# Expert-routing stage rebalanced: decode, softmax weights and index split move from VectorE to GpSimd, with one-hot building split and TensorE work reordered

A Trainium2 kernel in raw Bass, reviewed for correctness before it was run.

## The reference

~~~python
import numpy as np
import jax
import jax.numpy as jnp
def _softmax(x, axis=-1):
    return jax.nn.softmax(x, axis=axis)
def _gelu(x):
    return jax.nn.gelu(x, approximate=True)
def _silu(x):
    return jax.nn.silu(x)
def _sigmoid(x):
    return jax.nn.sigmoid(x)
def _layernorm(x, axis=-1, eps=1e-05):
    m = jnp.mean(x, axis=axis, keepdims=True)
    v = jnp.var(x, axis=axis, keepdims=True)
    return (x - m) / jnp.sqrt(v + eps)
def _scatter_add(tgt, idx, src, axis=0):
    return tgt.at[idx].add(src)
def _segment_sum(src, seg, n):
    return jax.ops.segment_sum(src, seg, n)
kernel_name = 'mk_seq_preln_d1_jaxref_r4_4c0f5b'
def setup_inputs(seed: int=0):
    np.random.seed(seed)
    _w = jnp.asarray
    def _L0_attn_setup():
        import jax, jax.numpy as jnp
        import numpy as np
        B, N, E, H = (2, 512, 256, 16)
        D = E // H
        EPS = 1e-05
        SCALE = D ** (-0.5)
        STD = 0.02
        key = jax.random.key(seed)
        ks = jax.random.split(key, 10)
        rn = lambda k, shape: jax.random.normal(k, shape, dtype=jnp.float32)
        x = rn(ks[0], (B, N, E))
        Wq = rn(ks[1], (E, E)) * STD
        Wk = rn(ks[2], (E, E)) * STD
        Wv = rn(ks[3], (E, E)) * STD
        Wo = rn(ks[4], (E, E)) * STD
        Wf1 = rn(ks[5], (E, D)) * STD
        Wf2 = rn(ks[6], (D, E)) * STD
        Wg1 = rn(ks[7], (E, D)) * STD
        Wg2 = rn(ks[8], (D, E)) * STD
        norm_weight = jnp.ones((E,), dtype=jnp.float32)
        return dict(x=x, Wq=Wq, Wk=Wk, Wv=Wv, Wo=Wo, Wf1=Wf1, Wf2=Wf2, Wg1=Wg1, Wg2=Wg2, norm_weight=norm_weight)
    _L0_attn_in = _L0_attn_setup()
    def _L0_ffn_setup():
        import jax, jax.numpy as jnp
        import numpy as np
        H = 8
        KD = 128
        TOPK = 8
        NUM_KEYS = 64
        N_EXPERTS = NUM_KEYS * NUM_KEYS
        N_DIM = 256
        BN_EPS = 1e-05
        def gelu_new(x):
            c = jnp.sqrt(jnp.asarray(2.0 / jnp.pi, x.dtype))
            return 0.5 * x * (1.0 + jnp.tanh(c * (x + 0.044715 * x * x * x)))
        key = jax.random.key(seed)
        ks = jax.random.split(key, 5)
        b, s = (2, 256)
        x = jax.random.normal(ks[0], (b, s, N_DIM), dtype=jnp.float32)
        w_q = jax.random.normal(ks[1], (N_DIM, 2 * H * KD), dtype=jnp.float32) * 0.02
        bn_gamma = jnp.ones((2 * H * KD,), dtype=jnp.float32)
        bn_beta = jnp.zeros((2 * H * KD,), dtype=jnp.float32)
        keys = jax.random.normal(ks[2], (H, NUM_KEYS, 2, KD), dtype=jnp.float32) * 0.02
        down_embed = jax.random.normal(ks[3], (N_EXPERTS, N_DIM), dtype=jnp.float32) * 0.02
        up_embed = jax.random.normal(ks[4], (N_EXPERTS, N_DIM), dtype=jnp.float32) * 0.02
        return {'x': x, 'w_q': w_q, 'bn_gamma': bn_gamma, 'bn_beta': bn_beta, 'keys': keys, 'down_embed': down_embed, 'up_embed': up_embed}
    _L0_ffn_in = _L0_ffn_setup()
    _d = {'L0_attn_x': _L0_attn_in['x'], 'L0_attn_Wq': _L0_attn_in['Wq'], 'L0_attn_Wk': _L0_attn_in['Wk'], 'L0_attn_Wv': _L0_attn_in['Wv'], 'L0_attn_Wo': _L0_attn_in['Wo'], 'L0_attn_Wf1': _L0_attn_in['Wf1'], 'L0_attn_Wf2': _L0_attn_in['Wf2'], 'L0_attn_Wg1': _L0_attn_in['Wg1'], 'L0_attn_Wg2': _L0_attn_in['Wg2'], 'L0_attn_norm_weight': _L0_attn_in['norm_weight'], 'L0_ffn_w_q': _L0_ffn_in['w_q'], 'L0_ffn_bn_gamma': _L0_ffn_in['bn_gamma'], 'L0_ffn_bn_beta': _L0_ffn_in['bn_beta'], 'L0_ffn_keys': _L0_ffn_in['keys'], 'L0_ffn_down_embed': _L0_ffn_in['down_embed'], 'L0_ffn_up_embed': _L0_ffn_in['up_embed']}
    _x0 = _d['L0_attn_x']
    _d['L0_attn_x'] = jax.random.normal(jax.random.fold_in(jax.random.key(seed), 1), (2, 4096, 256), dtype=_x0.dtype)
    del _x0
    return _d
def reference(L0_attn_x, L0_attn_Wq, L0_attn_Wk, L0_attn_Wv, L0_attn_Wo, L0_attn_Wf1, L0_attn_Wf2, L0_attn_Wg1, L0_attn_Wg2, L0_attn_norm_weight, L0_ffn_w_q, L0_ffn_bn_gamma, L0_ffn_bn_beta, L0_ffn_keys, L0_ffn_down_embed, L0_ffn_up_embed):
    def _L0_attn_ref(x, Wq, Wk, Wv, Wo, Wf1, Wf2, Wg1, Wg2, norm_weight):
        import jax, jax.numpy as jnp
        import numpy as np
        B, N, E, H = (2, 512, 256, 16)
        D = E // H
        EPS = 1e-05
        SCALE = D ** (-0.5)
        STD = 0.02
        b, n, e = x.shape
        q = jax.nn.silu(x @ Wq).reshape(b, n, H, D)
        k = jax.nn.silu(x @ Wk).reshape(b, n, H, D)
        v = (x @ Wv).reshape(b, n, H, D)
        f = jax.nn.sigmoid(x @ Wf1 @ Wf2).reshape(b, n, H, D)
        def step(S, qkvf):
            qt, kt, vt, ft = qkvf
            S = ft[..., :, None] * S + kt[..., :, None] * vt[..., None, :]
            ot = jnp.einsum('bhk,bhkv->bhv', qt, S)
            return (S, ot)
        S0 = jnp.zeros((b, H, D, D), x.dtype)
        xs = (jnp.moveaxis(q, 1, 0) * SCALE, jnp.moveaxis(k, 1, 0), jnp.moveaxis(v, 1, 0), jnp.moveaxis(f, 1, 0))
        _, o = jax.lax.scan(step, S0, xs)
        o = jnp.moveaxis(o, 0, 1).reshape(b, n, e)
        g = jax.nn.sigmoid(x @ Wg1 @ Wg2)
        og = (o * g).reshape(b, n, H, D)
        og = og * jax.lax.rsqrt(jnp.mean(og * og, axis=-1, keepdims=True) + EPS)
        o = og.reshape(b, n, e) * norm_weight
        return o @ Wo
    def _L0_ffn_ref(x, w_q, bn_gamma, bn_beta, keys, down_embed, up_embed):
        import jax, jax.numpy as jnp
        import numpy as np
        H = 8
        KD = 128
        TOPK = 8
        NUM_KEYS = 64
        N_EXPERTS = NUM_KEYS * NUM_KEYS
        N_DIM = 256
        BN_EPS = 1e-05
        def gelu_new(x):
            c = jnp.sqrt(jnp.asarray(2.0 / jnp.pi, x.dtype))
            return 0.5 * x * (1.0 + jnp.tanh(c * (x + 0.044715 * x * x * x)))
        b, n, d = x.shape
        q = jnp.einsum('bnd,de->bne', x, w_q)
        mean = jnp.mean(q, axis=(0, 1))
        var = jnp.var(q, axis=(0, 1))
        q = (q - mean) * jax.lax.rsqrt(var + BN_EPS) * bn_gamma + bn_beta
        q = q.reshape(b, n, 2, H, KD).transpose(2, 0, 1, 3, 4)
        sim = jnp.einsum('pbnhd,hkpd->pbnhk', q, keys)
        sx, ix = jax.lax.top_k(sim[0], TOPK)
        sy, iy = jax.lax.top_k(sim[1], TOPK)
        all_scores = (sx[..., :, None] + sy[..., None, :]).reshape(b, n, H, TOPK * TOPK)
        all_indices = (ix[..., :, None] * NUM_KEYS + iy[..., None, :]).reshape(b, n, H, TOPK * TOPK)
        scores, pk = jax.lax.top_k(all_scores, TOPK)
        indices = jnp.take_along_axis(all_indices, pk, axis=-1)
        wd = down_embed[indices]
        wu = up_embed[indices]
        h = jnp.einsum('bnd,bnhkd->bnhk', x, wd)
        h = gelu_new(h)
        h = jax.nn.softmax(scores, axis=-1) * h
        out = jnp.einsum('bnhk,bnhkd->bnd', h, wu)
        return out
    x = L0_attn_x
    x = x + _L0_attn_ref(_layernorm(x, axis=-1), L0_attn_Wq, L0_attn_Wk, L0_attn_Wv, L0_attn_Wo, L0_attn_Wf1, L0_attn_Wf2, L0_attn_Wg1, L0_attn_Wg2, L0_attn_norm_weight)
    x = x + _L0_ffn_ref(_layernorm(x, axis=-1), L0_ffn_w_q, L0_ffn_bn_gamma, L0_ffn_bn_beta, L0_ffn_keys, L0_ffn_down_embed, L0_ffn_up_embed)
    return x
_drawn_inputs = setup_inputs
def setup_inputs(seed=0):
    import zlib
    import numpy as np
    out = dict(_drawn_inputs(seed))
    spreads = {'L0_attn_norm_weight': (1.0, 0.2),
     'L0_ffn_bn_gamma': (1.0, 0.6),
     'L0_ffn_bn_beta': (0.0, 0.8)}
    factors = {'L0_attn_Wf1': 8.0,
     'L0_attn_Wf2': 8.0,
     'L0_attn_Wg1': 8.0,
     'L0_attn_Wg2': 8.0,
     'L0_ffn_w_q': 8.0,
     'L0_ffn_keys': 8.0,
     'L0_ffn_down_embed': 8.0,
     'L0_ffn_up_embed': 8.0}
    for name, (base, spread) in spreads.items():
        noise = np.random.default_rng([zlib.crc32(name.encode()), seed]).standard_normal(out[name].shape)
        drawn = base * np.exp(spread * noise) if base else spread * noise
        out[name] = jnp.asarray(drawn.astype(out[name].dtype))
    for name, factor in factors.items():
        out[name] = (out[name] * factor).astype(out[name].dtype)
    return out
~~~

## The kernel before

This version passed the check below.

Parts that the change does not touch are left out, as marked.

~~~python
import concourse.bass as bass
from concourse import mybir
from contextlib import ExitStack
BATCH, SEQ, E = 2, 4096, 256
HEADS, D = 16, 16
P = 128
TOKENS = BATCH * SEQ
EG = E // P
TILE = 512
SUB = TILE // P
STEPS = SEQ // TILE
LN_EPS = 1e-5
FH, KD, TOPK, KEYS = 8, 128, 8, 64
QG = 2 * FH
QC = QG * KD
SIMS = QG * KEYS
EHI, ELO = 128, 32
CAND = 20
XSCALE = 1024.0
PSCALE = 16384.0
GSCALE = 2.0 ** -24
SMALLEST = 2.0 ** -100
SUBTILES = TOKENS // P
f32 = mybir.dt.float32
f16 = mybir.dt.float16
bf16 = mybir.dt.bfloat16
u32 = mybir.dt.uint32
ALU = mybir.AluOpType
ACT = mybir.ActivationFunctionType
AX = mybir.AxisListType
PP_STEPS = 13
QUAD = 32
UNITS = EG * D
NS = 8
NPROD = 4
LAG = 3
def inner(ap, n):
    if len(ap.shape) == 2:
        return ap.rearrange("p (a o) -> p a o", o=1).broadcast_to([ap.shape[0], ap.shape[1], n])
    return ap.rearrange("p a (b o) -> p a b o", o=1).broadcast_to([*ap.shape, n])
def attention(nc, x, wq, wk, wv, wo, wf1, wf2, wg1, wg2, norm_w, c_ident, c_sel, c_red, c_bm, x1_dram, x2t_dram, cacc):
    x_v = x.rearrange("b (ts p) e -> b p ts e", p=P)
    x1_v = x1_dram.rearrange("(b ts p) e -> b p ts e", b=BATCH, p=P)
    x2t_v = x2t_dram.rearrange("m p k t -> p m k t")
    with ExitStack() as ctx:
        def sb(name, shape, dt=f32):
            return ctx.enter_context(nc.sbuf_tensor(name, shape, dt))
        def ps(name, shape):
            return ctx.enter_context(nc.psum_tensor(name, shape, f32))
        def sem(name):
            return ctx.enter_context(nc.semaphore(name))
        ident = sb("ident", [P, P])
        sel_f = sb("sel_f", [3 * QUAD, 4 * P])
        sel = sb("sel", [3 * QUAD, 4, P], bf16)
        red = sb("red", [P, D, P])
        bm = sb("bm", [P, P])
# ... lines 57 to 135 left out
        CARRIES = UNITS // 4
        STACKED = 12 * 16
        def none_before(n):
            return isinstance(n, int) and n == 0
        WLOADS = 13
        def passes(eng, body):
            body(0, True, False)
            with eng.Fori(1, STEPS - 1) as it:
                body(it, False, False)
            body(STEPS - 1, False, True)
        block = ctx.enter_context(nc.Block())
        @block.sync
        def _(sp):
            for dst, src in ((ident[:], c_ident), (sel_f[:], c_sel), (red[:].rearrange("p a b -> p (a b)"), c_red),
                             (bm[:], c_bm)):
                sp.dma_start(dst, src).then_inc(s_wload, 16)
            for dst, src in ((w_q, wq), (w_k, wk), (w_v, wv), (w_o, wo)):
                sp.dma_start(dst[:], src.rearrange("(c p) n -> p c n", p=P)).then_inc(s_wload, 16)
            sp.dma_start(nw[:], norm_w.rearrange("(c p) -> p c", p=P), allow_slow_non_contiguous=True).then_inc(s_wload, 16)
            sp.wait_ge(s_const, 1)
# ... lines 156 to 171 left out
            def stack(n, b):
# ... lines 173 to 175 left out
                for q in range(4):
                    for part in range(3):
                        sp.dma_start(v_s[b][part * QUAD:(part + 1) * QUAD, q], v_p[q * QUAD:(q + 1) * QUAD, part]).then_inc(s_vs, 16)
            load_in(0, 0, 0)
            load_in(1, 0, 1)
# ... lines 181 to 199 left out
        @block.gpsimd
        def _(pool):
            nc.gpsimd.memset(w_low[:], 0.0).then_inc(s_const, 1)
            nc.gpsimd.memset(mhalf[:], -0.5)
            nc.gpsimd.memset(eps[:], LN_EPS)
# ... lines 205 to 207 left out
            nc.gpsimd.memset(x2[:, :, E:E + 1], 1.0)
            pool.drain().then_inc(s_const, 1)
            def head_rstd(n):
                pool.wait_ge(s_var, n + 1)
                nc.gpsimd.tensor_tensor(rstd[:], veps[:], mhalf[:], ALU.pow).then_inc(s_rstd, 1)
            def tail_rstd(n):
                pool.wait_ge(s_var2, n + 1)
                nc.gpsimd.tensor_tensor(rstd2[:], veps2[:], mhalf[:], ALU.pow).then_inc(s_rstd2, 1)
            def heavy(n, b, tail, head):
                for u in range(UNITS):
                    pool.wait_ge(s_scan, n * UNITS + u + 1)
                    if u >= NPROD or not none_before(n):
                        pool.wait_ge(s_red, n * UNITS + u - NPROD + 1)
                    nc.gpsimd.tensor_tensor(prod[:, u % NPROD, :], state[:, u % NS, :], q_s[b][:, u // D, :],
                                            ALU.mult).then_inc(s_prod, 1)
# ... lines 223 to 303 left out
        def _(dve):
# ... lines 305 to 310 left out
            def head_stats(n):
# ... lines 312 to 317 left out
                dve.drain()
                nc.vector.tensor_scalar(veps[:], mv[:, :, 1], LN_EPS, None, ALU.add).then_inc(s_var, 1)
            def head_norm(n):
                dve.wait_ge(s_rstd, n + 1)
# ... lines 322 to 334 left out
            def head_split_rest(n):
                dve.drain()
                nc.vector.tensor_copy(v_p[:, 1], v_r[:])
                dve.drain()
                nc.vector.tensor_tensor(v_p[:, 2], v_r[:], v_p[:, 1], ALU.subtract).then_inc(s_vsplit, 1)
            def tail_gate(n, b, g):
                dve.wait_ge(s_red, n * UNITS + (g + 1) * D)
# ... lines 342 to 346 left out
            def tail_x1(n):
# ... lines 348 to 351 left out
                nc.vector.tensor_tensor(x1[:].rearrange("p s e -> p (s e)"), pm[:].rearrange("p c t -> p (c t)"),
                                        x_res[:].rearrange("p s e -> p (s e)"), ALU.add).then_inc(s_x1, 1)
            def tail_stats(n):
                dve.drain()
# ... lines 356 to 360 left out
                dve.drain()
                nc.vector.tensor_scalar(veps2[:], mv2[:, :, 1], LN_EPS, None, ALU.add).then_inc(s_var2, 1)
            def tail_norm(n):
                dve.wait_ge(s_rstd2, n + 1)
# ... lines 365 to 374 left out
            def tail_cacc(n):
                dve.wait_ge(s_cov, n + 1)
                nc.vector.tensor_tensor(cacc[:], pm[:, :, 0:E + 1], cacc[:], ALU.add).then_inc(s_cacc, 1)
            def kv_mult(n, b, u):
                dve.wait_ge(s_vb, n * UNITS + u + 1)
# ... lines 380 to 382 left out
            def scan(n, b, u):
# ... lines 384 to 387 left out
                nc.vector.tensor_tensor_scan(state[:, u % NS, :], f_s[b][:, u // D, :], kv[:, u % 2, :],
                                             carry[b][:, u:u + 1], ALU.mult, ALU.add).then_inc(s_scan, 1)
            def save_carry(n, b, j):
                dve.wait_ge(s_scan, n * UNITS + 4 * j + 4)
# ... lines 392 to 557 left out
def fold(nc, fw_q, gamma, beta, keys, down, up, c_ident, c_iota, c_iotac, cacc, res):
    m_w, m_c, ones3, ident, down_t, up_s, iota, iotac, scl = res
    with ExitStack() as ctx:
        def sb(name, shape, dt=f32):
            return ctx.enter_context(nc.sbuf_tensor(name, shape, dt))
        def ps(name, shape):
            return ctx.enter_context(nc.psum_tensor(name, shape, f32))
        def sem(name):
            return ctx.enter_context(nc.semaphore(name))
# ... lines 567 to 620 left out
        LOADS = 6
        NKEYT = QG // 8
        NWT = QG // 2
        NDT = EG * ELO // 4
        @block.sync
        def _(sp):
            sp.dma_start(stage[:], down.rearrange("(p l) c -> p l c", l=ELO)).then_inc(s_dn, 16)
            sp.dma_start(ident[:], c_ident).then_inc(s_id, 16)
            sp.dma_start(fq[:], fw_q.rearrange("(c p) n -> p c n", p=P)).then_inc(s_ld, 16)
# ... lines 630 to 634 left out
            sp.wait_ge(s_de, NDT)
            sp.dma_start(stage[:], up.rearrange("(p l) c -> p l c", l=ELO)).then_inc(s_up, 16)
        @block.gpsimd
        def _(pool):
            nc.gpsimd.memset(mh[:], -0.5).then_inc(s_pw, 1)
            pool.wait_ge(s_pw, 1)
            pool.wait_ge(s_v, 3)
            nc.gpsimd.tensor_tensor(s_bn[:], var[:], mh[:], ALU.pow).then_inc(s_pw, 1)
        @block.scalar
        def _(act):
# ... lines 645 to 734 left out
        def _(dve):
# ... lines 736 to 760 left out
            scale(0, stage[:].rearrange("p a b -> p (a b)"))
            nc.vector.tensor_scalar(stage[:], stage[:], scl[:, 0:1], None, ALU.mult).then_inc(s_ds, 1)
            nc.vector.tensor_scalar(mcol[:], cacc[:, :, E], 1.0 / TOKENS, None, ALU.mult).then_inc(s_v, 1)
            for j in range(NKEYT):
                nc.vector.tensor_copy(kt[:, j * 8:j * 8 + 8, :].rearrange("p a b -> p (a b)"), full()[:]).then_inc(s_ev, 1)
            for j in range(NWT):
                nc.vector.tensor_copy(wt[:, j * 2:j * 2 + 2, :].rearrange("p a b -> p (a b)"), full()[:]).then_inc(s_ev, 1)
            for j in range(NDT):
                dve.wait_ge(s_dh, j + 1)
                c, l4 = j % EG, j // EG
                nc.vector.tensor_tensor(down_t[:, 1, c, l4 * 4:l4 * 4 + 4, :].rearrange("p a b -> p (a b)"), bank[2 + j % 2][:],
                                        down_t[:, 0, c, l4 * 4:l4 * 4 + 4, :].rearrange("p a b -> p (a b)"),
                                        ALU.subtract).then_inc(s_dl, 1)
            nc.vector.tensor_copy(mrow[0:1, :], full()[0:1, 0:E]).then_inc(s_ev, 1)
            b = full()
            nc.vector.scalar_tensor_tensor(cc[:], cacc[:, :, 0:E], 1.0 / TOKENS,
                                           b[:, 0:EG * E].rearrange("p (c e) -> p c e", e=E),
                                           ALU.mult, ALU.subtract).then_inc(s_ev, 1)
            dve.drain().then_inc(s_v, 1)
            for j in range(NWT):
                nc.vector.tensor_tensor(yw[:, j % 2].rearrange("p a b -> p (a b)"), full()[:],
                                        wt[:, j * 2:j * 2 + 2, :].rearrange("p a b -> p (a b)"), ALU.mult).then_inc(s_ev, 1)
                dve.drain()
                nc.vector.tensor_reduce(var[:, j * 2:j * 2 + 2], yw[:, j % 2], AX.X, ALU.add)
            dve.drain()
            nc.vector.tensor_scalar(var[:], var[:], 0.0, LN_EPS, ALU.max, ALU.add).then_inc(s_v, 1)
            nc.vector.tensor_copy(mean[:], full()[:, 0:QG]).then_inc(s_ev, 1)
            dve.wait_ge(s_pw, 2)
            nc.vector.tensor_tensor(s_bn[:], s_bn[:], gam[:], ALU.mult)
            dve.drain()
            nc.vector.tensor_tensor(mean[:], mean[:], s_bn[:], ALU.mult)
            nc.vector.tensor_tensor(kts[:], kt[:], inner(s_bn[:], KEYS), ALU.mult)
            dve.drain()
            nc.vector.tensor_tensor(cst[:], bet[:], mean[:], ALU.subtract)
            dve.drain()
            nc.vector.tensor_copy(cst3[:], inner(cst[:], 3))
            dve.drain().then_inc(s_v, 1)
            for j in range(4):
# ... lines 799 to 803 left out
            scale(1, mf[:].rearrange("p a b -> p (a b)"))
            nc.vector.tensor_scalar(mf[:], mf[:], scl[:, 2:3], None, ALU.mult).then_inc(s_ms, 1)
            nc.vector.tensor_scalar(cf[:], cf[:], scl[0:3, 2:3], XSCALE, ALU.mult, ALU.mult)
            dve.drain()
            nc.vector.tensor_copy(c1[:], cf[:])
            dve.drain()
            nc.vector.tensor_tensor(cr[:], cf[:], c1[:], ALU.subtract)
            dve.drain()
            nc.vector.tensor_copy(c2[:], cr[:])
            dve.drain()
            nc.vector.tensor_tensor(c3[:], cr[:], c2[:], ALU.subtract)
            nc.vector.tensor_scalar(m_c[:], c1[:], ident[0:3, 0:1], None, ALU.mult)
            dve.drain()
            nc.vector.scalar_tensor_tensor(m_c[:], c2[:], ident[0:3, 1:2], m_c[:], ALU.mult, ALU.add)
            dve.drain()
            nc.vector.scalar_tensor_tensor(m_c[:], c3[:], ident[0:3, 2:3], m_c[:], ALU.mult, ALU.add)
            nc.vector.memset(ones3[:], 1.0)
            nc.vector.tensor_copy(iota[:].rearrange("p a b -> p (a b)"), io_f[:])
            nc.vector.tensor_copy(iotac[:].rearrange("p a b -> p (a b)"), ioc_f[:])
            dve.wait_ge(s_up, 16)
            scale(2, stage[:].rearrange("p a b -> p (a b)"))
            nc.vector.tensor_scalar(stage[:], stage[:], scl[:, 4:5], None, ALU.mult).then_inc(s_us, 1)
            dve.wait_ge(s_mh, 1)
            nc.vector.tensor_tensor(m_w[:, 1], mf[:], m_w[:, 0], ALU.subtract)
            dve.wait_ge(s_uh, 1)
            nc.vector.tensor_tensor(up_s[:, 1], stage[:], up_s[:, 0], ALU.subtract)
            nc.vector.tensor_scalar(scl[:, 6:7], scl[:, 1:2], 1.0 / XSCALE, None, ALU.mult)
            nc.vector.tensor_scalar(scl[:, 7:8], scl[:, 3:4], 1.0 / XSCALE, None, ALU.mult)
            nc.vector.tensor_scalar(scl[:, 8:9], scl[:, 0:1], GSCALE, None, ALU.mult)
            nc.vector.scalar_tensor_tensor(scl[:, 9:10], scl[:, 1:2], 1.0 / (GSCALE * PSCALE), scl[:, 5:6], ALU.mult, ALU.mult)
def experts(nc, x1_dram, x2t_dram, out, res):
    m_w, m_c, ones3, ident, down_t, up_s, iota, iotac, scl = res
    x1_v = x1_dram.rearrange("(m p) e -> p m e", p=P)
    x2t_v = x2t_dram.rearrange("m p k t -> p m k t")
    with ExitStack() as ctx:
        def sb(name, shape, dt=f32):
            return ctx.enter_context(nc.sbuf_tensor(name, shape, dt))
        def ps(name, shape):
            return ctx.enter_context(nc.psum_tensor(name, shape, f32))
        def sem(name):
            return ctx.enter_context(nc.semaphore(name))
        xt = [sb(f"ext{i}", [P, 2, EG, P], f16) for i in range(2)]
        x1 = [sb(f"ex1{i}", [P, E]) for i in range(2)]
        y = [sb(f"ey{i}", [P, E]) for i in range(2)]
        held = sb("held", [P, 1])
        s8 = sb("s8", [P, QG, TOPK])
        i8 = sb("i8", [P, QG, TOPK], u32)
        ix = sb("ix", [P, FH, TOPK])
        iy = sb("iy", [P, FH, TOPK])
        cand = sb("cand", [P, FH, CAND])
        code = sb("code", [P, FH, CAND])
        top = sb("top", [P, FH, TOPK])
        pos = sb("pos", [P, FH, TOPK], u32)
        posh = sb("posh", [P, FH, TOPK], f16)
        oh = sb("oh", [P, FH, CAND, TOPK], f16)
        ohc = sb("ohc", [P, FH, CAND, TOPK])
        ex = sb("ex", [P, FH, TOPK])
        rs = sb("rs", [P, FH])
        pf = sb("pf", [P, FH * TOPK])
        ph = sb("ph", [P, FH * TOPK], f16)
        ecode = sb("ecode", [P, FH * TOPK])
        ecu = sb("ecu", [P, FH * TOPK], u32)
        ehu = sb("ehu", [P, FH * TOPK], u32)
        elu = sb("elu", [P, FH * TOPK], u32)
        rt = sb("rt", [P, 3, P])
        rtt = sb("rtt", [P, 3, P], f16)
        uh = sb("uh", [P, EHI, P], f16)
        vl = sb("vl", [P, ELO, P], f16)
        gh = [sb(f"gh{i}", [P, ELO, P]) for i in range(2)]
        gp = sb("gp", [P, 2, ELO, P], f16)
        ps_s = ps("ps_s", [P, SIMS])
        ps_h = [ps(f"ps_h{i}", [P, 512]) for i in range(2)]
        ps_a = [ps(f"ps_a{i}", [P, 16, ELO]) for i in range(2)]
        ps_t = ps("ps_t", [P, 512])
        ps_o = ps("ps_o", [P, 512])
        s_xt = [sem(f"e_xt{i}") for i in range(2)]
        s_x1 = [sem(f"e_x1{i}") for i in range(2)]
        s_st = [sem(f"e_st{i}") for i in range(2)]
        s_sim = sem("e_sim")
        s_simu = sem("e_simu")
        s_top = sem("e_top")
        s_exp = sem("e_exp")
        s_oh = sem("e_oh")
        s_ohc = sem("e_ohc")
        s_rt = sem("e_rt")
        s_tr = sem("e_tr")
        s_rtt = sem("e_rtt")
        s_uv = sem("e_uv")
        s_a = sem("e_a")
        s_g = sem("e_g")
        s_h = sem("e_h")
        s_gh = sem("e_gh")
        s_gp = sem("e_gp")
        s_gl = sem("e_gl")
        s_o = sem("e_o")
        s_y = sem("e_y")
        HG = ELO // 4
        AG = P // 16
        def passes(eng, body):
            body(0, True, False)
            with eng.Fori(1, SUBTILES // 2 - 1) as it:
                body(it, False, False)
            body(SUBTILES // 2 - 1, False, True)
        block = ctx.enter_context(nc.Block())
        @block.sync
        def _(sp):
            def load_xt(m, it, i, fresh):
                if not fresh:
                    sp.wait_ge(s_h, (m - 1) * HG)
                sp.dma_start(xt[i][:].rearrange("p a c t -> p (a c t)"), x2t_v[:, bass.ds(m, 1), :, :].rearrange("p m k t -> p (m k t)")).then_inc(s_xt[i], 16)
            def load_x1(m, it, i, fresh):
                if not fresh:
                    sp.wait_ge(s_y, m - 1)
                sp.dma_start(x1[i][:], x1_v[:, bass.ds(m, 1), :].rearrange("p m e -> p (m e)")).then_inc(s_x1[i], 16)
# ... lines 918 to 924 left out
            def body(it, first, last):
                for i in range(2):
                    m = it * 2 + i
                    if not last:
                        load_xt(m + 2, it + 1, i, False)
                    if i == 1 or not first:
                        store(m - 1, it - 1 + i, 1 - i)
                        if i == 0 or not last:
                            load_x1(m + 1, it + i, 1 - i, False)
            passes(sp, body)
            store(SUBTILES - 1, SUBTILES // 2 - 1, 1)
            for i in range(2):
                sp.wait_ge(s_st[i], 16 * (SUBTILES // 2))
        @block.gpsimd
        def _(pool):
            def decode(m):
                pool.wait_ge(s_oh, m + 1)
                nc.gpsimd.tensor_tensor(ohc[:], oh[:], inner(code[:], TOPK), ALU.mult).then_inc(s_ohc, 1)
            def low(m, i):
                for j in range(AG):
                    pool.wait_ge(s_gp, m * AG + j + 1)
                    ts = slice(j * 16, (j + 1) * 16)
                    nc.gpsimd.tensor_tensor(gp[:, 1, :, ts], gh[i][:, :, ts], gp[:, 0, :, ts], ALU.subtract).then_inc(s_gl, 1)
            decode(0)
            decode(1)
            def body(it, first, last):
                for i in range(2):
                    m = it * 2 + i
                    low(m, i)
                    if not last:
                        decode(m + 2)
            passes(pool, body)
        @block.scalar
        def _(act):
            def softmax_exp(m):
                act.wait_ge(s_top, m + 1)
                nc.scalar.activation(ex[:], ex[:], ACT.Exp, scale=scl[:, 7:8]).then_inc(s_exp, 1)
            def turn(m):
                act.wait_ge(s_tr, m + 1)
                nc.scalar.activation(rtt[:].rearrange("p a b -> p (a b)"), ps_t[:, 0:3 * P], ACT.Copy).then_inc(s_rtt, 1)
            def gelu(m, i, fresh):
                if not fresh:
                    act.wait_ge(s_gl, (m - 1) * AG)
                for j in range(HG):
                    act.wait_ge(s_h, m * HG + j + 1)
                    nc.scalar.activation(gh[i][:, 4 * j:4 * j + 4, :].rearrange("p a b -> p (a b)"), ps_h[j % 2][:],
                                         ACT.Gelu_apprx_tanh, scale=scl[:, 6:7]).then_inc(s_gh, 1)
            def high(m, i, fresh, lo, hi):
                if lo == 0 and not fresh:
                    act.wait_ge(s_o, m)
                for j in range(lo, hi):
                    act.wait_ge(s_g, m * AG + j + 1)
                    ts = slice(j * 16, (j + 1) * 16)
                    nc.scalar.activation(gp[:, 0, :, ts], gh[i][:, :, ts], ACT.Copy).then_inc(s_gp, 1)
# ... lines 979 to 982 left out
            def body(it, first, last):
                for i in range(2):
                    m = it * 2 + i
                    high(m, i, first and i == 0, 0, 1)
                    if not (last and i == 1):
                        turn(m + 1)
                    high(m, i, first and i == 0, 1, AG)
                    if not (last and i == 1):
                        gelu(m + 1, 1 - i, first and i == 0)
# ... lines 992 to 995 left out
        def _(pe):
            def sims(m, it, i, fresh):
                pe.wait_ge(s_xt[i], it * 16 + 16)
                if not fresh:
                    pe.wait_ge(s_simu, m)
                for half in range(2):
                    cols = slice(half * 512, (half + 1) * 512)
                    nc.tensor.matmul(ps_s[:, cols], ones3[:], m_c[:, cols], start=True, stop=False)
                    for c in range(EG):
                        nc.tensor.matmul(ps_s[:, cols], xt[i][:, 0, c, :], m_w[:, 0, c, cols], start=False, stop=False)
                        nc.tensor.matmul(ps_s[:, cols], xt[i][:, 0, c, :], m_w[:, 1, c, cols], start=False, stop=False)
                        last = nc.tensor.matmul(ps_s[:, cols], xt[i][:, 1, c, :], m_w[:, 0, c, cols], start=False,
                                                stop=c == EG - 1)
                last.then_inc(s_sim, 1)
            def turn(m):
                pe.wait_ge(s_rt, m + 1)
                for j in range(3):
                    last = nc.tensor.transpose(ps_t[:, j * P:(j + 1) * P], rt[:, j, :], ident[:])
                last.then_inc(s_tr, 1)
            def hidden(m, i):
                for j in range(HG):
                    if not (isinstance(m, int) and m * HG + j < 2):
                        pe.wait_ge(s_gh, m * HG + j - 1)
                    for k in range(4):
                        out_k, l = ps_h[j % 2][:, k * P:(k + 1) * P], 4 * j + k
                        for c in range(EG):
                            nc.tensor.matmul(out_k, down_t[:, 0, c, l, :], xt[i][:, 0, c, :], start=c == 0, stop=False)
                            nc.tensor.matmul(out_k, down_t[:, 0, c, l, :], xt[i][:, 1, c, :], start=False, stop=False)
                            last = nc.tensor.matmul(out_k, down_t[:, 1, c, l, :], xt[i][:, 0, c, :], start=False,
                                                    stop=c == EG - 1)
                    last.then_inc(s_h, 1)
            def weights(m, lo, hi):
                if lo == 0:
                    pe.wait_ge(s_uv, m + 1)
                for j in range(lo, hi):
                    if not (isinstance(m, int) and m * AG + j < 2):
                        pe.wait_ge(s_g, m * AG + j - 1)
                    for t in range(16):
                        last = nc.tensor.matmul(ps_a[j % 2][:, t, :], uh[:, :, j * 16 + t], vl[:, :, j * 16 + t],
                                                start=True, stop=True)
                    last.then_inc(s_a, 1)
            def combine(m, fresh):
                pe.wait_ge(s_gl, m * AG + AG)
                if not fresh:
                    pe.wait_ge(s_y, m)
                for l in range(ELO):
                    nc.tensor.matmul(ps_o[:, 0:E], gp[:, 0, l, :], up_s[:, 0, l, :], start=l == 0, stop=False)
                    nc.tensor.matmul(ps_o[:, 0:E], gp[:, 0, l, :], up_s[:, 1, l, :], start=False, stop=False)
                    last = nc.tensor.matmul(ps_o[:, 0:E], gp[:, 1, l, :], up_s[:, 0, l, :], start=False, stop=l == ELO - 1)
                last.then_inc(s_o, 1)
            sims(0, 0, 0, True)
            hidden(0, 0)
            sims(1, 0, 1, False)
            turn(0)
            def body(it, first, last):
                for i in range(2):
                    m = it * 2 + i
                    weights(m, 0, 2)
                    if not (last and i == 1):
                        turn(m + 1)
                    weights(m, 2, AG)
                    if not last:
                        sims(m + 2, it + 1, i, False)
                    if not (last and i == 1):
                        hidden(m + 1, 1 - i)
                    combine(m, first and i == 0)
            passes(pe, body)
        @block.vector
        def _(dve):
            def route(m):
                dve.wait_ge(s_sim, m + 1)
                nc.vector.memset(held[:], 0.0)
                for g in range(QG):
                    nc.vector.max(s8[:, g, :], ps_s[:, g * KEYS:(g + 1) * KEYS])
                dve.drain()
                for g in range(QG):
                    last = nc.vector.max_index(i8[:, g, :], s8[:, g, :], ps_s[:, g * KEYS:(g + 1) * KEYS])
                last.then_inc(s_simu, 1)
                def pairs(dst, a, b):
                    nc.vector.tensor_tensor(dst[:, :, 0:8], inner(a[:, :, 0], 8), b[:, :, 0:8], ALU.add)
                    nc.vector.tensor_tensor(dst[:, :, 8:12], inner(a[:, :, 1], 4), b[:, :, 0:4], ALU.add)
                    for r in (2, 3):
                        nc.vector.tensor_tensor(dst[:, :, 8 + 2 * r:10 + 2 * r], inner(a[:, :, r], 2), b[:, :, 0:2], ALU.add)
                    nc.vector.tensor_tensor(dst[:, :, 16:20], a[:, :, 4:8], inner(b[:, :, 0], 4), ALU.add)
                pairs(cand, s8[:, 0:FH, :], s8[:, FH:QG, :])
                dve.drain()
                for h in range(FH):
                    nc.vector.max(top[:, h, :], cand[:, h, :])
                nc.vector.tensor_scalar(ix[:], i8[:, 0:FH, :], float(KEYS), None, ALU.mult)
                nc.vector.tensor_copy(iy[:], i8[:, FH:QG, :])
                dve.drain()
                for h in range(FH):
                    nc.vector.max_index(pos[:, h, :], top[:, h, :], cand[:, h, :])
                nc.vector.tensor_tensor(ex[:], top[:], inner(top[:, :, 0], TOPK), ALU.subtract).then_inc(s_top, 1)
                pairs(code, ix[:], iy[:])
                dve.drain()
                nc.vector.tensor_copy(posh[:], pos[:])
                dve.drain()
                nc.vector.tensor_tensor(oh[:], posh[:].rearrange("p h (o k) -> p h o k", o=1).broadcast_to([P, FH, CAND, TOPK]),
                                        iotac[:].rearrange("p (o c) k -> p o c k", o=1).broadcast_to([P, FH, CAND, TOPK]),
                                        ALU.is_equal).then_inc(s_oh, 1)
                dve.wait_ge(s_exp, m + 1)
                nc.vector.tensor_reduce(rs[:], ex[:], AX.X, ALU.add)
                dve.drain()
                nc.vector.reciprocal(rs[:], rs[:])
                dve.drain()
                nc.vector.scalar_tensor_tensor(pf[:].rearrange("p (h k) -> p h k", k=TOPK), ex[:], PSCALE, inner(rs[:], TOPK),
                                               ALU.mult, ALU.mult)
                dve.drain()
                nc.vector.tensor_copy(ph[:], pf[:])
                dve.drain()
                nc.vector.tensor_copy(rt[:, 2, 0:64], ph[:])
                nc.vector.tensor_tensor(rt[:, 2, 64:128], pf[:], ph[:], ALU.subtract)
                dve.wait_ge(s_ohc, m + 1)
                nc.vector.tensor_reduce(ecode[:].rearrange("p (h k) -> p h k", k=TOPK), ohc[:].rearrange("p h c k -> p h k c"),
                                        AX.X, ALU.add)
                dve.drain()
                nc.vector.tensor_copy(ecu[:], ecode[:])
                dve.drain()
                nc.vector.tensor_scalar(ehu[:], ecu[:], 5, None, ALU.logical_shift_right)
                nc.vector.tensor_scalar(elu[:], ecu[:], ELO - 1, None, ALU.bitwise_and)
                dve.drain()
                for part in range(2):
                    nc.vector.tensor_copy(rt[:, 0, part * 64:(part + 1) * 64], ehu[:])
                    last = nc.vector.tensor_copy(rt[:, 1, part * 64:(part + 1) * 64], elu[:])
                dve.drain().then_inc(s_rt, 1)
            def onehots(m, fresh):
                dve.wait_ge(s_rtt, m + 1)
                if not fresh:
                    dve.wait_ge(s_a, m * AG)
                def same(dst, row, n):
                    nc.vector.tensor_tensor(
                        dst.rearrange("p e (a b) -> p e a b", b=16),
                        rtt[:, row:row + 1, :].rearrange("p o (a b) -> p o a b", b=16).broadcast_to([P, n, P // 16, 16]),
                        iota[:, 0:n, :].rearrange("p e (o b) -> p e o b", o=1).broadcast_to([P, n, P // 16, 16]),
                        ALU.is_equal)
                same(vl[:], 1, ELO)
                same(uh[:], 0, EHI)
                dve.drain()
                nc.vector.tensor_tensor(vl[:], vl[:], rtt[:, 2:3, :].broadcast_to([P, ELO, P]), ALU.mult).then_inc(s_uv, 1)
            def gate(m, i):
                dve.wait_ge(s_gh, m * HG + HG)
                ghv = gh[i][:].rearrange("p l t -> p t l")
                for j in range(AG):
                    dve.wait_ge(s_a, m * AG + j + 1)
                    nc.vector.scalar_tensor_tensor(ghv[:, j * 16:(j + 1) * 16, :], ps_a[j % 2][:], scl[:, 8:9],
                                                   ghv[:, j * 16:(j + 1) * 16, :], ALU.mult, ALU.mult).then_inc(s_g, 1)
            def finish(m, it, i, fresh):
                dve.wait_ge(s_o, m + 1)
                dve.wait_ge(s_x1[i], it * 16 + 16)
                if not fresh:
                    dve.wait_ge(s_st[i], it * 16)
                nc.vector.scalar_tensor_tensor(y[i][:], ps_o[:, 0:E], scl[:, 9:10], x1[i][:], ALU.mult, ALU.add).then_inc(s_y, 1)
            route(0)
            onehots(0, True)
            route(1)
            def body(it, first, last):
                for i in range(2):
                    m = it * 2 + i
                    gate(m, i)
                    if i == 1:
                        finish(m - 1, it, 0, first)
                    elif not first:
                        finish(m - 1, it - 1, 1, isinstance(it, int) and it == 1)
                    if not (last and i == 1):
                        onehots(m + 1, False)
                    if not last:
                        route(m + 2)
            passes(dve, body)
            finish(SUBTILES - 1, SUBTILES // 2 - 1, 1, False)
def build(nc, x, wq, wk, wv, wo, wf1, wf2, wg1, wg2, norm_w, fw_q, gamma, beta, keys, down, up,
          c_ident, c_sel, c_red, c_bm, c_iota, c_iotac, out):
    x1_dram = nc.dram_tensor("x1_dram", (TOKENS, E), f32, kind="Internal").ap()
    x2t_dram = nc.dram_tensor("x2t_dram", (SUBTILES, P, 2 * EG, P), f16, kind="Internal").ap()
    with ExitStack() as ctx:
        cacc = ctx.enter_context(nc.sbuf_tensor("cacc", [P, EG, E + 1], f32))
        attention(nc, x, wq, wk, wv, wo, wf1, wf2, wg1, wg2, norm_w, c_ident, c_sel, c_red, c_bm, x1_dram, x2t_dram, cacc)
        def sb(name, shape, dt=f32):
            return ctx.enter_context(nc.sbuf_tensor(name, shape, dt))
        res = (
            sb("m_w", [P, 2, EG, SIMS], f16),
            sb("m_c", [3, SIMS], bf16),
            sb("ones3", [3, P], bf16),
            sb("ident2", [P, P]),
            sb("down_t", [P, 2, EG, ELO, EHI], f16),
            sb("up_s", [P, 2, ELO, E], f16),
            sb("iota", [P, EHI, 16], f16),
            sb("iotac", [P, CAND, TOPK], f16),
            sb("scl", [P, 10]),
        )
        fold(nc, fw_q, gamma, beta, keys, down, up, c_ident, c_iota, c_iotac, cacc, res)
        experts(nc, x1_dram, x2t_dram, out.rearrange("b t e -> (b t) e"), res)
INPUTS = ["L0_attn_x", "L0_attn_Wq", "L0_attn_Wk", "L0_attn_Wv", "L0_attn_Wo", "L0_attn_Wf1", "L0_attn_Wf2", "L0_attn_Wg1",
          "L0_attn_Wg2", "L0_attn_norm_weight", "L0_ffn_w_q", "L0_ffn_bn_gamma", "L0_ffn_bn_beta", "L0_ffn_keys",
          "L0_ffn_down_embed", "L0_ffn_up_embed"]
def constants():
    import numpy as np
    k, m = np.arange(P)[:, None, None], np.arange(P)[None, None, :]
    dv = np.arange(D)[None, :, None]
    row, i = np.arange(3 * QUAD)[:, None, None] % QUAD, np.arange(4)[None, :, None]
    sel = (row // 4 == m // D) & (row % 4 == i)
    red = (k // D == m // D) & (m % D == dv)
    bm = np.arange(P)[:, None] // D == np.arange(P)[None, :] // D
    f = np.float32
    return {
# ... lines 1201 to 1204 left out
        "c_iota": np.tile(np.repeat(np.arange(EHI), 16), (P, 1)).astype(f),
        "c_iotac": np.tile(np.repeat(np.arange(CAND), TOPK), (P, 1)).astype(f),
    }
def kernel(**inputs):
    import numpy as np
    import concourse.bacc as bacc
    from concourse.bass_utils import run_bass_kernel_spmd
    nc = bacc.Bacc("TRN2", target_bir_lowering=False, num_devices=1)
    arrays = {f"in_{n}": np.ascontiguousarray(inputs[n]) for n in INPUTS} | constants()
    wv = arrays["in_L0_attn_Wv"].reshape(E, EG, HEADS // EG, 4, 4).transpose(0, 1, 3, 2, 4)
    arrays["in_L0_attn_Wv"] = np.ascontiguousarray(wv.reshape(E, E))
    args = [nc.dram_tensor(n, a.shape, mybir.dt.from_np(a.dtype), kind="ExternalInput").ap() for n, a in arrays.items()]
    args.append(nc.dram_tensor("out_x", (BATCH, SEQ, E), f32, kind="ExternalOutput").ap())
    build(nc, *args)
    r = run_bass_kernel_spmd(nc, [arrays], core_ids=[0])
    return r.results[0]["out_x"]
~~~

## The change

The change shortens VectorE's serial path in `experts`. Candidate-code construction, the multiplication by the softmax reciprocal, the fp16 hi/lo split, the split of expert codes into high and low digits and the weighting of `vl` all move to GpSimd as `decode`, `parts` and `weigh`. Integer shift and mask become float arithmetic that rounds through a large constant. TensorE issues `sims(m + 2)` before `weights(m)`, and `onehots` is cut in two so that `route` can run between the halves.

~~~diff
--- before.py
+++ after.py
@@ -15,11 +15,13 @@
 QC = QG * KD
 SIMS = QG * KEYS
 EHI, ELO = 128, 32
 CAND = 20
+TURN_AT = 4
 XSCALE = 1024.0
 PSCALE = 16384.0
 GSCALE = 2.0 ** -24
+ROUNDER = 2.0 ** 23
 SMALLEST = 2.0 ** -100
 SUBTILES = TOKENS // P
 f32 = mybir.dt.float32
 f16 = mybir.dt.float16
@@ -37,8 +39,14 @@
 def inner(ap, n):
     if len(ap.shape) == 2:
         return ap.rearrange("p (a o) -> p a o", o=1).broadcast_to([ap.shape[0], ap.shape[1], n])
     return ap.rearrange("p a (b o) -> p a b o", o=1).broadcast_to([*ap.shape, n])
+def pairs(eng, dst, a, b):
+    eng.tensor_tensor(dst[:, :, 0:8], inner(a[:, :, 0], 8), b[:, :, 0:8], ALU.add)
+    eng.tensor_tensor(dst[:, :, 8:12], inner(a[:, :, 1], 4), b[:, :, 0:4], ALU.add)
+    for r in (2, 3):
+        eng.tensor_tensor(dst[:, :, 8 + 2 * r:10 + 2 * r], inner(a[:, :, r], 2), b[:, :, 0:2], ALU.add)
+    eng.tensor_tensor(dst[:, :, 16:20], a[:, :, 4:8], inner(b[:, :, 0], 4), ALU.add)
 def attention(nc, x, wq, wk, wv, wo, wf1, wf2, wg1, wg2, norm_w, c_ident, c_sel, c_red, c_bm, x1_dram, x2t_dram, cacc):
     x_v = x.rearrange("b (ts p) e -> b p ts e", p=P)
     x1_v = x1_dram.rearrange("(b ts p) e -> b p ts e", b=BATCH, p=P)
     x2t_v = x2t_dram.rearrange("m p k t -> p m k t")
@@ -858,14 +866,14 @@
         oh = sb("oh", [P, FH, CAND, TOPK], f16)
         ohc = sb("ohc", [P, FH, CAND, TOPK])
         ex = sb("ex", [P, FH, TOPK])
         rs = sb("rs", [P, FH])
+        rp = sb("rp", [P, FH])
         pf = sb("pf", [P, FH * TOPK])
         ph = sb("ph", [P, FH * TOPK], f16)
         ecode = sb("ecode", [P, FH * TOPK])
-        ecu = sb("ecu", [P, FH * TOPK], u32)
-        ehu = sb("ehu", [P, FH * TOPK], u32)
-        elu = sb("elu", [P, FH * TOPK], u32)
+        eh = sb("eh", [P, FH * TOPK])
+        el = sb("el", [P, FH * TOPK])
         rt = sb("rt", [P, 3, P])
         rtt = sb("rtt", [P, 3, P], f16)
         uh = sb("uh", [P, EHI, P], f16)
         vl = sb("vl", [P, ELO, P], f16)
@@ -887,9 +895,13 @@
         s_ohc = sem("e_ohc")
         s_rt = sem("e_rt")
         s_tr = sem("e_tr")
         s_rtt = sem("e_rtt")
-        s_uv = sem("e_uv")
+        s_v1 = sem("e_v1")
+        s_vp = sem("e_vp")
+        s_u1 = sem("e_u1")
+        s_rs = sem("e_rs")
+        s_ec = sem("e_ec")
         s_a = sem("e_a")
         s_g = sem("e_g")
         s_h = sem("e_h")
         s_gh = sem("e_gh")
@@ -937,23 +949,63 @@
                 sp.wait_ge(s_st[i], 16 * (SUBTILES // 2))
         @block.gpsimd
         def _(pool):
             def decode(m):
+                pool.wait_ge(s_simu, m + 1)
+                nc.gpsimd.tensor_scalar(ix[:], i8[:, 0:FH, :], float(KEYS), None, ALU.mult)
+                nc.gpsimd.tensor_copy(iy[:], i8[:, FH:QG, :])
+                pool.drain()
+                pairs(nc.gpsimd, code, ix[:], iy[:])
+                pool.drain()
                 pool.wait_ge(s_oh, m + 1)
                 nc.gpsimd.tensor_tensor(ohc[:], oh[:], inner(code[:], TOPK), ALU.mult).then_inc(s_ohc, 1)
+            def parts(m, fresh):
+                pool.wait_ge(s_rs, m + 1)
+                nc.gpsimd.tensor_scalar(rp[:], rs[:], PSCALE, None, ALU.mult)
+                pool.drain()
+                nc.gpsimd.tensor_tensor(pf[:].rearrange("p (h k) -> p h k", k=TOPK), ex[:], inner(rp[:], TOPK), ALU.mult)
+                pool.drain()
+                nc.gpsimd.tensor_copy(ph[:], pf[:])
+                pool.drain()
+                if not fresh:
+                    pool.wait_ge(s_tr, m)
+                nc.gpsimd.tensor_copy(rt[:, 2, 0:64], ph[:])
+                nc.gpsimd.tensor_tensor(rt[:, 2, 64:128], pf[:], ph[:], ALU.subtract)
+                pool.wait_ge(s_ec, m + 1)
+                nc.gpsimd.tensor_scalar(eh[:], ecode[:], 1.0 / ELO, -(ELO - 1) / (2.0 * ELO), ALU.mult, ALU.add)
+                pool.drain()
+                nc.gpsimd.tensor_scalar(eh[:], eh[:], ROUNDER, None, ALU.add)
+                pool.drain()
+                nc.gpsimd.tensor_scalar(eh[:], eh[:], -ROUNDER, None, ALU.add)
+                pool.drain()
+                nc.gpsimd.tensor_scalar(el[:], eh[:], float(ELO), None, ALU.mult)
+                pool.drain()
+                for part in range(2):
+                    nc.gpsimd.tensor_copy(rt[:, 0, part * 64:(part + 1) * 64], eh[:])
+                    nc.gpsimd.tensor_tensor(rt[:, 1, part * 64:(part + 1) * 64], ecode[:], el[:], ALU.subtract)
+                pool.drain().then_inc(s_rt, 1)
+            def weigh(m):
+                pool.wait_ge(s_v1, m + 1)
+                nc.gpsimd.tensor_tensor(vl[:], vl[:], rtt[:, 2:3, :].broadcast_to([P, ELO, P]), ALU.mult).then_inc(s_vp, 1)
             def low(m, i):
                 for j in range(AG):
                     pool.wait_ge(s_gp, m * AG + j + 1)
                     ts = slice(j * 16, (j + 1) * 16)
                     nc.gpsimd.tensor_tensor(gp[:, 1, :, ts], gh[i][:, :, ts], gp[:, 0, :, ts], ALU.subtract).then_inc(s_gl, 1)
             decode(0)
+            parts(0, True)
+            weigh(0)
             decode(1)
+            parts(1, False)
             def body(it, first, last):
                 for i in range(2):
                     m = it * 2 + i
                     low(m, i)
+                    if not (last and i == 1):
+                        weigh(m + 1)
                     if not last:
                         decode(m + 2)
+                        parts(m + 2, False)
             passes(pool, body)
         @block.scalar
         def _(act):
             def softmax_exp(m):
@@ -1025,9 +1077,10 @@
                                                     stop=c == EG - 1)
                     last.then_inc(s_h, 1)
             def weights(m, lo, hi):
                 if lo == 0:
-                    pe.wait_ge(s_uv, m + 1)
+                    pe.wait_ge(s_u1, m + 1)
+                    pe.wait_ge(s_vp, m + 1)
                 for j in range(lo, hi):
                     if not (isinstance(m, int) and m * AG + j < 2):
                         pe.wait_ge(s_g, m * AG + j - 1)
                     for t in range(16):
@@ -1049,91 +1102,64 @@
             turn(0)
             def body(it, first, last):
                 for i in range(2):
                     m = it * 2 + i
-                    weights(m, 0, 2)
+                    if not last:
+                        sims(m + 2, it + 1, i, False)
+                    weights(m, 0, TURN_AT)
                     if not (last and i == 1):
                         turn(m + 1)
-                    weights(m, 2, AG)
-                    if not last:
-                        sims(m + 2, it + 1, i, False)
+                    weights(m, TURN_AT, AG)
                     if not (last and i == 1):
                         hidden(m + 1, 1 - i)
                     combine(m, first and i == 0)
             passes(pe, body)
         @block.vector
         def _(dve):
-            def route(m):
+            def route(m, fresh):
+                if not fresh:
+                    dve.wait_ge(s_rt, m)
                 dve.wait_ge(s_sim, m + 1)
                 nc.vector.memset(held[:], 0.0)
                 for g in range(QG):
                     nc.vector.max(s8[:, g, :], ps_s[:, g * KEYS:(g + 1) * KEYS])
                 dve.drain()
+                pairs(nc.vector, cand, s8[:, 0:FH, :], s8[:, FH:QG, :])
                 for g in range(QG):
                     last = nc.vector.max_index(i8[:, g, :], s8[:, g, :], ps_s[:, g * KEYS:(g + 1) * KEYS])
                 last.then_inc(s_simu, 1)
-                def pairs(dst, a, b):
-                    nc.vector.tensor_tensor(dst[:, :, 0:8], inner(a[:, :, 0], 8), b[:, :, 0:8], ALU.add)
-                    nc.vector.tensor_tensor(dst[:, :, 8:12], inner(a[:, :, 1], 4), b[:, :, 0:4], ALU.add)
-                    for r in (2, 3):
-                        nc.vector.tensor_tensor(dst[:, :, 8 + 2 * r:10 + 2 * r], inner(a[:, :, r], 2), b[:, :, 0:2], ALU.add)
-                    nc.vector.tensor_tensor(dst[:, :, 16:20], a[:, :, 4:8], inner(b[:, :, 0], 4), ALU.add)
-                pairs(cand, s8[:, 0:FH, :], s8[:, FH:QG, :])
-                dve.drain()
                 for h in range(FH):
                     nc.vector.max(top[:, h, :], cand[:, h, :])
-                nc.vector.tensor_scalar(ix[:], i8[:, 0:FH, :], float(KEYS), None, ALU.mult)
-                nc.vector.tensor_copy(iy[:], i8[:, FH:QG, :])
-                dve.drain()
+                dve.drain()
+                nc.vector.tensor_tensor(ex[:], top[:], inner(top[:, :, 0], TOPK), ALU.subtract).then_inc(s_top, 1)
                 for h in range(FH):
                     nc.vector.max_index(pos[:, h, :], top[:, h, :], cand[:, h, :])
-                nc.vector.tensor_tensor(ex[:], top[:], inner(top[:, :, 0], TOPK), ALU.subtract).then_inc(s_top, 1)
-                pairs(code, ix[:], iy[:])
                 dve.drain()
                 nc.vector.tensor_copy(posh[:], pos[:])
-                dve.drain()
+                dve.wait_ge(s_exp, m + 1)
+                nc.vector.tensor_reduce(rs[:], ex[:], AX.X, ALU.add)
+                dve.drain()
+                nc.vector.reciprocal(rs[:], rs[:]).then_inc(s_rs, 1)
                 nc.vector.tensor_tensor(oh[:], posh[:].rearrange("p h (o k) -> p h o k", o=1).broadcast_to([P, FH, CAND, TOPK]),
                                         iotac[:].rearrange("p (o c) k -> p o c k", o=1).broadcast_to([P, FH, CAND, TOPK]),
                                         ALU.is_equal).then_inc(s_oh, 1)
-                dve.wait_ge(s_exp, m + 1)
-                nc.vector.tensor_reduce(rs[:], ex[:], AX.X, ALU.add)
-                dve.drain()
-                nc.vector.reciprocal(rs[:], rs[:])
-                dve.drain()
-                nc.vector.scalar_tensor_tensor(pf[:].rearrange("p (h k) -> p h k", k=TOPK), ex[:], PSCALE, inner(rs[:], TOPK),
-                                               ALU.mult, ALU.mult)
-                dve.drain()
-                nc.vector.tensor_copy(ph[:], pf[:])
-                dve.drain()
-                nc.vector.tensor_copy(rt[:, 2, 0:64], ph[:])
-                nc.vector.tensor_tensor(rt[:, 2, 64:128], pf[:], ph[:], ALU.subtract)
+            def experts_of(m):
                 dve.wait_ge(s_ohc, m + 1)
                 nc.vector.tensor_reduce(ecode[:].rearrange("p (h k) -> p h k", k=TOPK), ohc[:].rearrange("p h c k -> p h k c"),
-                                        AX.X, ALU.add)
-                dve.drain()
-                nc.vector.tensor_copy(ecu[:], ecode[:])
-                dve.drain()
-                nc.vector.tensor_scalar(ehu[:], ecu[:], 5, None, ALU.logical_shift_right)
-                nc.vector.tensor_scalar(elu[:], ecu[:], ELO - 1, None, ALU.bitwise_and)
-                dve.drain()
-                for part in range(2):
-                    nc.vector.tensor_copy(rt[:, 0, part * 64:(part + 1) * 64], ehu[:])
-                    last = nc.vector.tensor_copy(rt[:, 1, part * 64:(part + 1) * 64], elu[:])
-                dve.drain().then_inc(s_rt, 1)
-            def onehots(m, fresh):
+                                        AX.X, ALU.add).then_inc(s_ec, 1)
+            def same(dst, row, n):
+                return nc.vector.tensor_tensor(
+                    dst.rearrange("p e (a b) -> p e a b", b=16),
+                    rtt[:, row:row + 1, :].rearrange("p o (a b) -> p o a b", b=16).broadcast_to([P, n, P // 16, 16]),
+                    iota[:, 0:n, :].rearrange("p e (o b) -> p e o b", o=1).broadcast_to([P, n, P // 16, 16]),
+                    ALU.is_equal)
+            def onehot_low(m, fresh):
                 dve.wait_ge(s_rtt, m + 1)
                 if not fresh:
                     dve.wait_ge(s_a, m * AG)
-                def same(dst, row, n):
-                    nc.vector.tensor_tensor(
-                        dst.rearrange("p e (a b) -> p e a b", b=16),
-                        rtt[:, row:row + 1, :].rearrange("p o (a b) -> p o a b", b=16).broadcast_to([P, n, P // 16, 16]),
-                        iota[:, 0:n, :].rearrange("p e (o b) -> p e o b", o=1).broadcast_to([P, n, P // 16, 16]),
-                        ALU.is_equal)
-                same(vl[:], 1, ELO)
-                same(uh[:], 0, EHI)
-                dve.drain()
-                nc.vector.tensor_tensor(vl[:], vl[:], rtt[:, 2:3, :].broadcast_to([P, ELO, P]), ALU.mult).then_inc(s_uv, 1)
+                same(vl[:], 1, ELO).then_inc(s_v1, 1)
+            def onehot_high(m):
+                same(uh[:], 0, EHI).then_inc(s_u1, 1)
             def gate(m, i):
                 dve.wait_ge(s_gh, m * HG + HG)
                 ghv = gh[i][:].rearrange("p l t -> p t l")
                 for j in range(AG):
@@ -1145,11 +1171,14 @@
                 dve.wait_ge(s_x1[i], it * 16 + 16)
                 if not fresh:
                     dve.wait_ge(s_st[i], it * 16)
                 nc.vector.scalar_tensor_tensor(y[i][:], ps_o[:, 0:E], scl[:, 9:10], x1[i][:], ALU.mult, ALU.add).then_inc(s_y, 1)
-            route(0)
-            onehots(0, True)
-            route(1)
+            route(0, True)
+            experts_of(0)
+            onehot_low(0, True)
+            route(1, False)
+            onehot_high(0)
+            experts_of(1)
             def body(it, first, last):
                 for i in range(2):
                     m = it * 2 + i
                     gate(m, i)
@@ -1157,11 +1186,15 @@
                         finish(m - 1, it, 0, first)
                     elif not first:
                         finish(m - 1, it - 1, 1, isinstance(it, int) and it == 1)
                     if not (last and i == 1):
-                        onehots(m + 1, False)
+                        onehot_low(m + 1, False)
                     if not last:
-                        route(m + 2)
+                        route(m + 2, False)
+                    if not (last and i == 1):
+                        onehot_high(m + 1)
+                    if not last:
+                        experts_of(m + 2)
             passes(dve, body)
             finish(SUBTILES - 1, SUBTILES // 2 - 1, 1, False)
 def build(nc, x, wq, wk, wv, wo, wf1, wf2, wg1, wg2, norm_w, fw_q, gamma, beta, keys, down, up,
           c_ident, c_sel, c_red, c_bm, c_iota, c_iotac, out):
~~~

## The check

The check is the build for the chip, then a run in the instruction-level simulator with its race detector on. The run must end, and the outputs must be finite and agree with the reference within bounds. The ways it can end:

A. it passes
B. a data race: two accesses to the same memory (SBUF, PSUM or DRAM) that nothing orders, a PSUM bank conflict among them
C. a semaphore race: a wait that different increments can meet, or an increment or clear that is not ordered with a wait and can change what the wait sees
D. deadlock or hang: instructions wait on each other for ever, whether the build finds the cycle, the simulator stops, or the run times out
E. NaN or inf turns up in an output or on the way
F. wrong values: finite, but they differ from the reference by more than the check allows
G. a read of memory that was never written or still holds another tile's data, or an access out of bounds
H. the build refuses the kernel: no space, an operand or instruction that the hardware rules do not allow, or a check of the builder such as low-precision accumulation
I. the chip stops the program with an error

## The review, before the run

**Numerics of the digit split (least trusted).** `parts` replaces an exact shift and mask with `ecode/32 - 31/64`, then `+ ROUNDER`, then `- ROUNDER`, where `ROUNDER = 2.0 ** 23`.
- Write the code as 32h + l. The first step is exact and gives h + (2l − 31)/64.
- For h ≥ 1 the sum lies above 2^23, where fp32 spacing is 1. It rounds to h, which is correct.
- For h = 0 and l ≤ 15 the value is negative, so the sum falls below 2^23, where spacing is 0.5.
- Code 0: 8388608 − 0.484375 stores as 8388607.5, and subtracting gives `eh = -0.5`.
- l = 0..7 all lie below −0.25 and give −0.5. At l = 8, −15/64 rounds to 0.
- For codes 0..7, `el` is therefore −16 and the low digit becomes l + 16. The high digit −0.5 matches no row of `iota`, so `same(uh[:], 0, EHI)` yields all zeros.
- Those experts drop out silently, with finite output. A constant of 1.5·2^23 would avoid this.

**Size of that error.** With near-uniform selection, 8 of 4096 experts take about 1/512 of the 64 picks per token. That is roughly one token in eight. The weights are scaled by 8, so a lost expert with a large softmax weight changes outputs by tenths. Overall relative RMS error is near 1–2 %. The kernel's hi/lo products suggest much tighter bounds.

**Second doubt: `cand` on VectorE.** `pairs(nc.vector, cand, ...)` is now followed by sixteen `max_index` and then `nc.vector.max(top[:, h, :], cand[:, h, :])`. The drain between them is gone. Neither a wait nor a drain orders this read after write. The Trainium skill's VectorE page says the per-op flush is not a visibility fence, though one intervening op hid the staleness on silicon. A detector that ignores distance reports a race in `route(0)`.

**Buffers checked**
- `i8`: Pool reads after `s_simu`, which sits on the last `max_index`. The old code relied on the same in-order completion to free `ps_s`.
- `ex`, `rs`, `oh`, `i8` reuse: `dve.wait_ge(s_rt, m)` opens `route(m)`, after `parts(m-1)` has drained.
- `ohc`: `decode(m+1)` follows the `s_ec` wait of `parts(m)`, so `experts_of(m)` has read it.
- `ecode`: `experts_of(m+1)` follows `route(m+1)`, which waited for `parts(m)`.
- `rt`: `pool.wait_ge(s_tr, m)` protects it from the earlier transpose.
- `ps_t` and `rtt`: `turn(m+1)` needs `s_rt` m+2. That follows `weigh(m)` on Pool and `experts_of(m+1)` on VectorE, itself after `onehot_high(m)`. All three readers are covered.
- `vl`, `uh`: reuse waits on `s_a` at m·AG, and TensorE waits on both `s_u1` and `s_vp`.
- `posh` to `oh`: the drain after `tensor_reduce` lies between them.
- Pool chains: each dependent pair in `decode` and `parts` has a drain.

**Deadlock.** `sims(m+2)` needs `s_simu` m+2, given by `route(m+1)` in VectorE's body m−1. Its load needs `finish(m-2)`, also in that body, and `hidden(m)`, already done. `turn(m+1)` needs `parts(m+1)`, fed by `experts_of(m+1)` before `gate(m)`. In the prologue, `sims(1)` precedes `turn(0)`, and the opening wait of `route(1)` needs only `s_rt` 1. No cycle appears.

**Counts.** `decode` and `parts` run for 0, 1 and m+2 up to 63, so 64 each. `weigh`, `onehot_low` and `onehot_high` also run 64 times. Every new semaphore has one incrementing engine.

**Build.** SBUF use falls: two fp32 tiles replace three u32 tiles, plus a small `rp`. Pool touches no PSUM. Mixed fp32/fp16 operands on Pool already occur in `low`.

**Softmax weights.** `PSCALE` is a power of two, so moving it onto `rs` changes nothing.

Chances: A 5 %, B 38 %, C 1 %, D 2 %, E 1 %, F 50 %, G 1 %, H 2 %, I 0 %.

Forecast: F

## The result

The version failed with a data race.

~~~text
RaceCondition: Single-core race (core 0)
READ(cand) without proper synchronization with prior op WRITE(cand) which is DVE instruction #1871, but this READ is only synchronized with DVE instructions through #1870.
Prior Instruction I-9033 : DVE TensorTensor out=[dt.float32@cand_set:[[160, 128], [20, 8], [1, 8]]] in=[dt.float32@s8_set:[[128, 128], [8, 8], [0, 8]], dt.float32@s8_set+64:[[128, 128], [1, 64]]] op=AluOpType.add 
Current Instruction I-9054 : DVE Max out=[dt.float32@top_set:[[64, 128], [1, 8]]] in=[dt.float32@cand_set:[[160, 128], [1, 20]]] 
~~~

## The repair

A later version passed the same check. Against the failing version:

~~~diff
--- before.py
+++ after.py
@@ -1121,18 +1121,19 @@
                 dve.wait_ge(s_sim, m + 1)
                 nc.vector.memset(held[:], 0.0)
                 for g in range(QG):
                     nc.vector.max(s8[:, g, :], ps_s[:, g * KEYS:(g + 1) * KEYS])
                 dve.drain()
                 pairs(nc.vector, cand, s8[:, 0:FH, :], s8[:, FH:QG, :])
                 for g in range(QG):
                     last = nc.vector.max_index(i8[:, g, :], s8[:, g, :], ps_s[:, g * KEYS:(g + 1) * KEYS])
                 last.then_inc(s_simu, 1)
+                dve.drain()
                 for h in range(FH):
                     nc.vector.max(top[:, h, :], cand[:, h, :])
                 dve.drain()
                 nc.vector.tensor_tensor(ex[:], top[:], inner(top[:, :, 0], TOPK), ALU.subtract).then_inc(s_top, 1)
                 for h in range(FH):
                     nc.vector.max_index(pos[:, h, :], top[:, h, :], cand[:, h, :])
                 dve.drain()
                 nc.vector.tensor_copy(posh[:], pos[:])
                 dve.wait_ge(s_exp, m + 1)
~~~

## Why

**The fault.** In `route`, the passing version wrote `cand`, drained, and then read it: `pairs(cand, s8[:, 0:FH, :], s8[:, FH:QG, :])`, `dve.drain()`, then `nc.vector.max(top[:, h, :], cand[:, h, :])`. The change moves the adds ahead of the sixteen `max_index` instructions and drops the drain that stood between the adds and the maxima. The new order is:

- `dve.drain()`
- `pairs(nc.vector, cand, s8[:, 0:FH, :], s8[:, FH:QG, :])`
- sixteen `nc.vector.max_index(i8[:, g, :], ...)`, the last with `.then_inc(s_simu, 1)`
- `nc.vector.max(top[:, h, :], cand[:, h, :])`

The remaining drain stands before the write to `cand`, so it cannot cover it. The increment of `s_simu` does not help either. `decode` on GpSimd and `sims` on TensorE wait for it, but VectorE does not wait for it before reading `cand`.

**How the message comes about.** The prior instruction writes `cand_set` as `[[160, 128], [20, 8], [1, 8]]` from the start of the tile. That is `dst[:, :, 0:8]`, the first add of `pairs`. Its second input, `s8_set+64`, is `s8[:, FH:QG, :]`.

The current instruction is a `Max` that reads `[[160, 128], [1, 20]]` from the start of `cand_set` and writes the start of `top_set`, which is `h = 0`. `pairs` issues five adds and the loop issues sixteen `max_index`. Twenty-one instructions from I-9033 lead to I-9054, which matches the tool.

The add is DVE #1871, and the read is synchronised only through #1870. So the last ordering point VectorE had passed lies just before the first add, where the remaining drain stands. The distance of twenty instructions counts for nothing with the detector. The tool names only the first add, but the `Max` reads all twenty columns, so the other four adds are equally unordered.

**The repair.** It adds one line, `dve.drain()`, after `last.then_inc(s_simu, 1)` and before the maxima. All five adds then finish before any `max` reads `cand`. This is a true ordering and not a way of quieting the checker, because it restores the write, drain, read pattern of the old code. The new place keeps the signal to GpSimd and TensorE ahead of the drain. A drain directly after `pairs` should also order the accesses (not run). Every other line of the hunk is context.

**What the repair says about the other suspicion.** The digit split with `ROUNDER` is untouched by the repair, and the repaired version passed. That arithmetic therefore does not fail this check.

**Not settled.** The bounds of the comparison are not shown. By fp32 arithmetic, codes 0 to 7 still come out as `eh = -0.5`. The runs do not separate a tolerated loss of those experts from a mistake in that reading.

## On a chip

Harm on a chip is possible in principle but not shown here. The Trainium skill's page "VectorE: DVE Perf Modes" says that the flush after each op does not make a same-engine read after write safe, yet in its measurements one intervening DVE op removed the stale read, and here at least sixteen `max_index` intervene. No run on hardware is shown.

## The review in hindsight

The review named the cause but chose another letter. Under "Second doubt" it wrote that "The drain between them is gone" and that "A detector that ignores distance reports a race in `route(0)`". That is the failure, and it still gave F 50 % against B 38 %.

Two steps went wrong. The first was "The kernel's hi/lo products suggest much tighter bounds". The check's bounds were never seen, so the step from a 1–2 % error to a failed comparison was assumed. The repaired version keeps those `ROUNDER` lines and passes.

The second was the order of events. The check ends in one of the listed ways. A race in `route` is met while the simulation runs, and outputs are compared only after the run ends. Even a certain value error would have come second.

The silicon remark about one intervening op may also have softened the race, although the check uses a detector. The code gave a hint on that point. In the old `route`, `ix` and `iy` were drained before `pairs(code, ix[:], iy[:])` although eight `max_index` and the `ex` subtraction also stood between. The removed `cand` drain was the one place in the new `route` where this habit was broken.

## What to carry to other kernels

When instructions are reordered within one engine's stream, list each write-then-read pair again and find the drain, or the wait on the write itself, on a later compute instruction of that engine or on something that another engine signals after waiting for one of these, that now lies between the two. A drain before the write does not order that write against a later read, and unrelated instructions in between do not count for the race detector. A semaphore increment orders nothing for an engine that waits neither for it nor, through other engines, for something that follows it. When two faults are suspected, place them in time: a race found during the run comes before a comparison of outputs.
